# A change to a kernel

A Trainium2 kernel in raw Bass. Each change is traced through the code before it is run; then its result is given, and at the end why.

## The inputs

The reference program's inputs, by name, type and shape:

~~~text
x: float32 [2, 64, 1024]
ctx_4096: float32 [2, 1024, 1024]
L0_xattn_x1_scale: float32 [1]
L0_xattn_x1_zp: float32 [1]
L0_xattn_x2_scale: float32 [1]
L0_xattn_x2_zp: float32 [1]
L0_attn_in_proj_w: float32 [18560, 1024]
L0_attn_conv_w: float32 [10240, 1, 4]
L0_attn_conv_b: float32 [10240]
L0_attn_dt_bias: float32 [128]
L0_attn_A_log: float32 [128]
L0_attn_D: float32 [128]
L0_attn_norm_w: float32 [8192]
L0_attn_out_proj_w: float32 [1024, 8192]
L0_ffn_base_W: float32 [1024, 1024]
L0_ffn_router_W: float32 [8, 1024]
L0_ffn_lora_A: float32 [8, 1024, 16]
L0_ffn_lora_B: float32 [8, 16, 1024]
L1_xattn_W_lin1: float32 [128, 512]
L1_xattn_b_lin1: float32 [128]
L1_xattn_W_lin2: float32 [128, 512]
L1_xattn_b_lin2: float32 [128]
L1_xattn_W_conv1: float32 [64, 128]
L1_xattn_W_conv2: float32 [128, 128]
L1_xattn_W_conv3: float32 [64, 256]
L1_attn_weight: float32 [1024, 1024]
L1_attn_mask: int32 [1024, 1024]
L1_ffn_w12: float32 [2048, 1024]
L1_ffn_b12: float32 [2048]
L1_ffn_w3: float32 [1024, 1024]
L1_ffn_b3: float32 [1024]
~~~

## The kernel

This version passes the check below. Parts that the changes do not touch are left out, as marked.

~~~python
from contextlib import ExitStack
import concourse.bass as bass
from concourse import mybir
F32 = mybir.dt.float32
F16 = mybir.dt.float16
BF16 = mybir.dt.bfloat16
I32 = mybir.dt.int32
ALU = mybir.AluOpType
ACT = mybir.ActivationFunctionType
AX = mybir.AxisListType.X
P = 128
B, L, D = 2, 64, 1024
T = B * L
KC = D // P
HALF = 512
# ... lines 16 to 20 left out
NH, HD, NG, NS, CK = 128, 64, 8, 128, 4
# ... lines 22 to 27 left out
N = 1024
C = 64
NM = 4
WIN = 10
NHEAD = 4
CH = C // NHEAD
NT = N // P
BITS = 10
def fcopy(ap, dims, offset=0):
    return bass.AP(tensor=ap.tensor, offset=ap.offset + offset, ap=[list(ap.ap[0])] + [list(d) for d in dims])
class Kit:
# ... lines 39 to 42 left out
    def sem(self, name):
        return self.ctx.enter_context(self.nc.semaphore(name))
# ... lines 45 to 54 left out
def norm_vector(nc, v, k, n):
# ... lines 56 to 60 left out
    for i in range(2):
        cols = slice(i * HALF, (i + 1) * HALF)
        nc.vector.tensor_scalar(k.h[:, cols], k.x[:, cols], k.mv[:, 0:1], k.rstd[:, 0:1], ALU.subtract, ALU.mult).then_inc(n.stat, 1)
# ... lines 64 to 78 left out
def norm_copy_scalar(nc, act, k, n, banks=(0, 1)):
    act.wait_ge(n.turned, n.turns(1))
    nc.scalar.copy(k.hT[:, 0:4, :], k.ps[:, banks[0], :].rearrange("p (c t) -> p c t", t=P)).then_inc(n.copied, 1)
# ... lines 82 to 84 left out
def stage_quantised_product(nc, k, dr):
    CHUNKS, BUFS, KPC = 8, 8, 2
    with ExitStack() as ctx:
# ... lines 88 to 94 left out
        sc = k.sb("scales", [P, 4], F32, ctx)
# ... lines 96 to 101 left out
        s_x, s_sc, s_co = k.sem("q_x_in"), k.sem("q_scales_in"), k.sem("q_coords_in")
# ... lines 103 to 113 left out
        def _(sp):
            sp.dma_start(k.x[:, :], dr["x"]).then_inc(s_x, 16)
            for i, name in enumerate(("L0_xattn_x1_scale", "L0_xattn_x1_zp", "L0_xattn_x2_scale", "L0_xattn_x2_zp")):
                sp.dma_start(sc[:, i:i + 1], dr[name].partition_broadcast(P)).then_inc(s_sc, 16)
# ... lines 118 to 133 left out
        def _(pool):
            nc.gpsimd.memset(k.ident[:, :], 0.0).then_inc(s_const0, 1)
# ... lines 136 to 148 left out
        def _(v):
# ... lines 150 to 153 left out
            v.wait_ge(s_sc, 64)
            nc.vector.reciprocal(rec[:, 0:1], sc[:, 0:1]).then_inc(s_prm, 1)
            nc.vector.reciprocal(rec[:, 1:2], sc[:, 2:3]).then_inc(s_prm, 1)
            for i in range(2):
                nc.vector.tensor_scalar(off[:, i:i + 1], sc[:, 2 * i + 1:2 * i + 2], -1.0, QMID, ALU.mult, ALU.add).then_inc(s_prm, 1)
            nc.vector.tensor_tensor(s12[:, :], sc[:, 0:1], sc[:, 2:3], ALU.mult).then_inc(s_prm, 1)
            v.wait_ge(n.stat, n.stats(6))
            v.wait_ge(s_prm, 5)
            nc.vector.tensor_scalar(q1f, k.h[:, :], rec[:, 0:1], sc[:, 1:2], ALU.mult, ALU.add).then_inc(s_q1, 1)
# ... lines 163 to 165 left out
            nc.vector.tensor_scalar(q1[:, :], q1f, ROUND, ROUND + QMID, ALU.add, ALU.subtract).then_inc(s_q1, 1)
# ... lines 167 to 177 left out
            nc.vector.tensor_copy(k.coord[:, :], k.ps[:, 7, 0:B * 3 * NT]).then_inc(k.coord_ready, 1)
            for c in range(CHUNKS):
# ... lines 180 to 184 left out
                nc.vector.tensor_scalar(q2[:, b, kc:kc + KPC, :], buf, ROUND, ROUND + QMID, ALU.add, ALU.subtract).then_inc(s_q2, 1)
            v.wait_ge(s_mm, 1)
            v.wait_ge(s_q1, 9)
            for h in range(2):
                cols = slice(h * HALF, (h + 1) * HALF)
# ... lines 190 to 192 left out
            for h in range(2):
                cols = slice(h * HALF, (h + 1) * HALF)
# ... lines 195 to 201 left out
        def _(act):
# ... lines 203 to 206 left out
            for c in range(CHUNKS):
                if c == 2:
# ... lines 209 to 211 left out
                    for b in range(B):
                        nc.scalar.copy(q1z[:, b, :, b * L:(b + 1) * L], turned[:, :, b * L:(b + 1) * L]).then_inc(s_q1z, 1)
                buf = cbuf[c % BUFS]
                act.wait_ge(s_ctx[c % BUFS], 16 * (c // BUFS + 1))
                nc.scalar.activation(buf, buf, ACT.Identity, bias=sc[:, 3:4], scale=rec[:, 1:2]).then_inc(s_aff, 1)
        @block.tensor
        def _(pe):
            pe.wait_ge(s_const, 3)
            pe.wait_ge(s_co, 32)
            nc.tensor.transpose(k.ps[:, 7, 0:B * 3 * NT], crow[:, :], k.ident[0:B * 3 * NT, 0:B * 3 * NT]).then_inc(s_ct, 1)
# ... lines 222 to 242 left out
class SortKeys:
# ... lines 244 to 249 left out
    def link(self, ins):
        self.done += 1
        ins.then_inc(self.s_key, 1)
# ... lines 253 to 273 left out
        for var, order in enumerate(((0, 1, 2), (1, 0, 2))):
# ... lines 275 to 277 left out
    def transform(self, bits):
        vec, link = self.nc.vector, self.link
        X = [self.flat(1, i) for i in range(3)]
# ... lines 281 to 292 left out
    def finish(self):
        vec, w, link = self.nc.vector, self.w, self.link
        X = [self.flat(1, i) for i in range(3)]
# ... lines 296 to 317 left out
        vec.transpose(w.rows[:, :], self.k.keys[:, :]).then_inc(self.s_key, 1)
# ... lines 319 to 321 left out
def stage_mixer(nc, k, dr):
    TP = L + CK - 1
    NPAR = CK + 3
    G0 = 5
    with ExitStack() as ctx:
# ... lines 327 to 355 left out
        w.rows = sb("w_rows", [P, NM * B * NT])
        sem = lambda name: k.sem(f"m_{name}")
# ... lines 358 to 373 left out
        ps = k.ps
# ... lines 375 to 378 left out
        def _(sp):
# ... lines 380 to 382 left out
            def load_xg(g, q, first):
# ... lines 384 to 388 left out
                src = dr["w_in"][bass.ds(blk, 4)] if not first else dr["w_in"][blk:blk + 4]
                sp.dma_start(chunk(q), src.rearrange("j p c -> p j c")).then_inc(k.ring_in[q], 16)
            def load_out(g, h, first):
# ... lines 392 to 397 left out
                src = dr["w_out"][blk:blk + 4] if first else dr["w_out"][bass.ds(blk, 4)]
                sp.dma_start(chunk(4 + h), src.rearrange("j p c -> p j c")).then_inc(k.ring_in[4 + h], 16)
# ... lines 400 to 419 left out
            sp.dma_start(k.ring[:, 0:KC, :], dr["base_w"]).then_inc(k.moe_in, 16)
            sp.dma_start(k.ring[:, 8:10, :].rearrange("p a c -> p (a c)")[:, 0:KC * (ER + NE)], dr["lora_a_router"]).then_inc(k.moe_in, 16)
            sp.dma_start(k.ring[:, 10, :], dr["lora_b"]).then_inc(k.moe_in, 16)
        @block.tensor
        def _(pe):
            norm_tensor(nc, pe, k, n)
            pe.wait_ge(n.copied, n.copies)
            def project(weights, q, blocks):
                bank = q % 2
# ... lines 429 to 442 left out
            nc.tensor.transpose(ps[:, 2, P:2 * P], dta[:, :], k.ident[:, :]).then_inc(s_dtt, 1)
# ... lines 444 to 467 left out
            def group(g, first, final=False):
# ... lines 469 to 501 left out
                for h in range(GH):
                    for b in range(B):
                        rows = slice(b * L, (b + 1) * L)
# ... lines 505 to 518 left out
        def _(act):
# ... lines 520 to 528 left out
            def pad(bank, half):
                for b in range(B):
                    ins = nc.scalar.copy(xpad[:, 4 * half:4 * half + 4, b, CK - 1:TP],
                                         ps[:, bank, :].rearrange("p (j t) -> p j t", t=T)[:, :, b * L:(b + 1) * L])
                ins.then_inc(s_evac, 1)
# ... lines 534 to 554 left out
            def group(g, first, final=False):
# ... lines 556 to 574 left out
                for h in range(2):
# ... lines 576 to 578 left out
                    for j in range(4 * h, 4 * h + 4):
                        ins = nc.scalar.mul((xc if final else yn)[:, j, :], y[:, j, :], parg[:, j, CK + 2:CK + 3])
                    ins.then_inc(s_yn, 1)
# ... lines 582 to 589 left out
        def _(v):
# ... lines 591 to 619 left out
            def convolve(half, params, c):
                for i in range(CK):
# ... lines 622 to 624 left out
                    for j in range(4):
                        src, dst = xpad[:, 4 * half + j, :, tap:tap + L], xc[:, 4 * half + j, :].rearrange("p (b l) -> p b l", b=B)
                        if i == 0:
                            ins = vec.tensor_scalar(dst, src, params(j, tap), params(j, CK), ALU.mult, ALU.add)
                        else:
                            ins = vec.scalar_tensor_tensor(out=dst, in0=src, scalar=params(j, tap), in1=dst, op0=ALU.mult, op1=ALU.add)
                        ins.then_inc(s_cv, 1)
# ... lines 632 to 643 left out
            def rank(g):
                vec.tensor_copy(kcol[:, :], k.keys[:, bass.ds(g * NT, NT)]).then_inc(s_rk, 1)
# ... lines 646 to 659 left out
                vec.tensor_reduce(k.rank[:, bass.ds(g * NT, NT)], racc[:, :, :], AX, ALU.add).then_inc(s_rk, 1)
# ... lines 661 to 666 left out
            def after_out(g, bank=6):
# ... lines 668 to 671 left out
                for c in range(2):
                    cols = slice(c * HALF, (c + 1) * HALF)
                    vec.scalar_tensor_tensor(out=k.x[:, cols], in0=ps[:, bank + c, :], scalar=grs[:, 0:1], in1=k.x[:, cols],
                                             op0=ALU.mult, op1=ALU.add).then_inc(s_xup, 1)
            def group(g, first, final=False):
                if not first:
                    v.wait_ge(s_yn, 2 * g)
                vec.tensor_copy(parg[:, :, :].rearrange("p j c -> p (j c)"), par[:, bass.ds(g, 1), :].rearrange("p a c -> p (a c)")).then_inc(s_pg, 1)
# ... lines 680 to 693 left out
                vec.tensor_tensor(MT[:, :, :], decay[:, :, :], fcopy(gm[:, bass.ds(g, 1), :], [[0, GH], [1, L]]), ALU.mult).then_inc(s_M, 1)
# ... lines 695 to 698 left out
                for h in range(2):
                    v.wait_ge(s_xT, 2 * g + h + 1)
                    vec.tensor_tensor(xs[:, h * HALF:(h + 1) * HALF].rearrange("p (a d) -> p a d", d=HD),
                                      ps[:, 2 + h, :].rearrange("p (a d) -> p a d", d=HD),
                                      fcopy(dt_tok[:, bass.ds(g * GH + 8 * h, 8)], [[1, 8], [0, HD]]), ALU.mult).then_inc(s_xs, 1)
# ... lines 704 to 729 left out
        def _(pool):
            gp = nc.gpsimd
            gp.memset(tri_le[:, :], 1.0).then_inc(s_const0, 1)
            gp.memset(tri_gt[:, :], 0.0).then_inc(s_const0, 1)
            gp.memset(tri_s[:, :], 1.0).then_inc(s_const0, 1)
            gp.memset(ones[:, :], 1.0).then_inc(s_const, 1)
            gp.memset(xpad[:, :, :, :], 0.0).then_inc(s_const, 1)
# ... lines 737 to 740 left out
            for b in range(B):
                rows, cols = slice(b * L, (b + 1) * L), slice(b * L, (b + 1) * L)
# ... lines 743 to 745 left out
                gp.memset(tri_gt[rows, cols], 1.0).then_inc(s_const, 1)
# ... lines 747 to 750 left out
            def scaled_steps(g, first):
# ... lines 752 to 755 left out
                gp.tensor_tensor(seg_rhs[:, :, :], fcopy(adt_tok[:, bass.ds(g * GH, GH)], [[1, GH], [0, L]]),
                                 fcopy(tri_le[:, :], [[0, GH], [1, L]]), ALU.mult).then_inc(s_rhs, 1)
            def load_keys(g, first):
# ... lines 759 to 762 left out
                pool.dma_start(krow[:, :], bass.AP(tensor=row.tensor, offset=row.offset, ap=[[0, P], [1, N]])).then_inc(s_krow, 16)
                pool.dma_start(mchunk[:, :], dr["mask_t"][bass.ds(g * P, P), :]).then_inc(s_mch, 16)
            def gated(g, first):
                for h in range(2):
# ... lines 767 to 770 left out
                    gp.tensor_tensor(half(y), half(z), half(sgate), ALU.mult).then_inc(s_y, 1)
                pool.wait_ge(s_ysq, g + 1)
                for i, n in enumerate((4, 2, 1)):
# ... lines 774 to 776 left out
                    gp.tensor_tensor(flat(0), flat(0), flat(n), ALU.add).then_inc(s_sq, 1)
            pool.wait_ge(s_ext, 2)
            gp.partition_all_reduce(w.allmax[:, :], w.ext[:, :], P, bass.bass_isa.ReduceOp.max).then_inc(s_allmax, 1)
# ... lines 780 to 785 left out
            for q in range(4):
                pool.dma_start(bass.AP(tensor=keyd.tensor, offset=keyd.offset + q * row, ap=[[P, row], [row * P, 2], [1, row]]),
                               w.rows[q * row:(q + 1) * row, :].rearrange("c (a p) -> c a p", a=2)).then_inc(s_kd, 16)
# ... lines 789 to 799 left out
def stage_lora_experts(nc, k, dr):
    SCALING = 2.0
    with ExitStack() as ctx:
        sb = lambda name, shape, dt=F32: k.sb(name, shape, dt, ctx)
        prob, nmax, esum, ersum = sb("prob", [P, NE]), sb("nmax", [P, 1]), sb("esum", [P, 1]), sb("ersum", [P, 1])
        gt, eq, before = sb("gt", [P, NE, NE]), sb("eq", [P, NE, NE]), sb("before", [P, NE, NE])
        place, wsel = sb("place", [P, NE]), sb("wsel", [P, NE])
        mid, midT = sb("mid", [P, ER]), sb("midT", [P, T])
        sem = lambda name: k.sem(f"e_{name}")
# ... lines 809 to 811 left out
        ps = k.ps
# ... lines 813 to 818 left out
        def _(pe):
# ... lines 820 to 831 left out
            nc.tensor.transpose(ps[:, 5, 0:P], mid[:, :], k.ident[:, :]).then_inc(s_mt, 1)
            pe.wait_ge(s_mc, 1)
            for c in range(2):
                nc.tensor.matmul(ps[:, 3 + c, :], midT[:, :], k.ring[:, 10, c * HALF:(c + 1) * HALF], start=False, stop=True).then_inc(s_out, 1)
            hold_clock(nc, k, 7, 2 * HOLD)
        @block.scalar
        def _(act):
# ... lines 839 to 843 left out
            nc.scalar.copy(midT[:, :], ps[:, 5, 0:P]).then_inc(s_mc, 1)
            load_root(nc, k)
        @block.vector
        def _(v):
# ... lines 848 to 851 left out
            def link(ins):
                done[0] += 1
                ins.then_inc(s_r, 1)
# ... lines 855 to 877 left out
            vec.tensor_tensor(mid[:, :].rearrange("p (e r) -> p e r", e=NE), ps[:, 2, 0:ER].rearrange("p (e r) -> p e r", e=NE),
                              fcopy(wsel[:, :], [[1, NE], [0, RANK]]), ALU.mult).then_inc(s_r, 1)
            one_hots(range(4, PERMS))
            for c in range(2):
                cols = slice(c * HALF, (c + 1) * HALF)
                v.wait_ge(s_out, c + 1)
                vec.tensor_tensor(k.x[:, cols], ps[:, 3 + c, :], k.x[:, cols], ALU.add).then_inc(s_x, 1)
# ... lines 885 to 892 left out
def stage_sparse_linear_and_ffn(nc, k, dr, out):
    MB = D // P
    with ExitStack() as ctx:
# ... lines 896 to 900 left out
        sem = lambda name: k.sem(f"f_{name}")
# ... lines 902 to 905 left out
        ps = k.ps
        block = ctx.enter_context(nc.Block())
        @block.sync
        def _(sp):
# ... lines 910 to 916 left out
            for c in range(2):
                sp.wait_ge(s_fin, c + 1)
                sp.dma_start(out.rearrange("b l d -> (b l) d")[:, c * HALF:(c + 1) * HALF], k.x[:, c * HALF:(c + 1) * HALF]).then_inc(s_store, 16)
# ... lines 920 to 969 left out
        def _(v):
            norm_vector(nc, v, k, n5)
            norm_copy_vector(nc, v, k, n5)
            for c in range(2):
                cols = slice(c * HALF, (c + 1) * HALF)
                v.wait_ge(s_sp, c + 1)
                nc.vector.tensor_tensor(k.x[:, cols], ps[:, 2 + c, :], k.x[:, cols], ALU.add).then_inc(s_x, 1)
# ... lines 977 to 986 left out
            for c in range(2):
                cols = slice(c * HALF, (c + 1) * HALF)
                v.wait_ge(s_out, c + 1)
                nc.vector.tensor_tensor(k.x[:, cols], ps[:, 6 + c, :], k.x[:, cols], ALU.add).then_inc(s_fin, 1)
STEP, TRIO = 24, 3
STEPS = -(-N // STEP)
LEAD = WIN // 2
ROWS = TRIO * WIN
COLS = STEP * WIN
LASTN = N - LEAD - (STEPS - 1) * STEP + LEAD
REG = LASTN - LEAD
# ... lines 998 to 1000 left out
PERMS = 10
PRODUCTS = NM * B * NT
PHASES = 4
FIRST = 2 * PHASES
LAST = 3
TURN_LAG, PV_LAG, LINEAR_LAG, REDUCE_LAG = 2, 4, 5, 6
SCALE = 256.0
# ... lines 1008 to 1014 stand in the diff
def perm_buffer(layer, j):
    return (j if layer == 1 else PRODUCTS - 1 - j) % PERMS
class CloudConstants:
    def __init__(self, k):
        self.iota = k.sb("iota", [P, N], F16)
        self.X = [k.sb(f"X{u}", [P, 4, STEP // TRIO * 32], F16) for u in range(2)]
# ... lines 1021 to 1023 left out
        self.f16 = k.sb("f16", [P, N + STEP], F16)
        self.WC = [k.sb("WC1", [P, 3, P], BF16), k.sb("WC2", [P, 2, P], BF16)]
        self.lin_n, self.lin_c = k.sb("lin_n", [P, 2, 2, P], F32), k.sb("lin_c", [P, 2, NM, P], F32)
        self.conv, self.blin = k.sb("conv_t", [P, 2, P], F32), k.sb("b_lin", [P, 2, 1], F32)
        self.filled, self.shaped = k.sem("c_filled"), k.sem("c_shaped")
def cloud_constants(nc, pool, k, c):
    gp = nc.gpsimd
    for whole in (c.X[0], c.X[1], c.PP[0], c.PP[1], c.conv_d, c.blocks, c.f16, c.WC[0], c.WC[1]):
        gp.memset(whole[(slice(None),) * len(whole.shape)], 0.0).then_inc(c.filled, 1)
    gp.memset(c.rows_u[:, :], 1.0).then_inc(c.filled, 1)
    gp.memset(c.cols_v[:, :, :], -FAR).then_inc(c.filled, 1)
    gp.iota(c.iota[:, :], [[1, N]], base=0, channel_multiplier=0, allow_small_or_imprecise_dtypes=True).then_inc(c.filled, 1)
    pool.wait_ge(c.filled, 12)
    for q in range(4):
        gp.memset(c.blocks[32 * q:32 * q + 32, 32 * q:32 * q + 32], 1.0).then_inc(c.filled, 1)
    pool.wait_ge(c.filled, 16)
    made = 0
    for r in range(2):
        half = slice(r * C, (r + 1) * C)
        for m, cnt, value in ((c.rows_u[half, :].rearrange("p (s i) -> p s i", i=32), 4, 1.0), (c.cols_v[half, :, :], SLOTS, FAR)):
            gp.affine_select(out=m, in_=m, compare_op=ALU.is_ge, fill=0.0, base=0, pattern=[[0, cnt], [1, m.shape[2]]],
                             channel_multiplier=-WIN).then_inc(c.shaped, 1)
            pool.wait_ge(c.shaped, made + 1)
            gp.affine_select(out=m, in_=m, compare_op=ALU.is_ge, fill=0.0, base=WIN - 1, pattern=[[0, cnt], [-1, m.shape[2]]],
                             channel_multiplier=WIN).then_inc(c.shaped, 1)
            pool.wait_ge(c.shaped, made + 2)
            gp.affine_select(out=m, in_=m, compare_op=ALU.is_ge, fill=value, base=30, pattern=[[0, cnt], [0, m.shape[2]]],
                             channel_multiplier=-1).then_inc(c.shaped, 1)
            pool.wait_ge(c.shaped, made + 3)
            gp.affine_select(out=m, in_=m, compare_op=ALU.is_ge, fill=0.0, base=31, pattern=[[0, cnt], [0, m.shape[2]]],
# ... lines 1054 to 1056 left out
class Cloud:
    def __init__(self, k, ctx):
        sb = lambda name, shape, dt=F32: k.sb(name, shape, dt, ctx)
        made = k.cloud
        self.iota, self.X, self.PP, self.rows_u, self.cols_v = made.iota, made.X, made.PP, made.rows_u, made.cols_v
        self.conv_d, self.blocks, self.f16, self.WC = made.conv_d, made.blocks, made.f16, made.WC
        slots = lambda first, count: k.ring[:, first:first + count, :].rearrange("p a n -> p (a n)")
        self.perm = k.perm
# ... lines 1065 to 1070 stand in the diff
        self.fTr = k.ring[:, 0:4, :]
        self.S = [sb(f"S{u}", [P, 2 * SLOTS, ROWS]) for u in range(2)]
        self.mx = [sb(f"mx{u}", [P, 2 * SLOTS]) for u in range(2)]
        self.den = [sb(f"den{u}", [P, 2 * SLOTS]) for u in range(2)]
        self.PT = [sb(f"PT{u}", [P, 4, 2 * SLOTS, 32, 2], F16) for u in range(2)]
        self.PC = [sb(f"P_turned{u}", [P, 2 * SLOTS, 32, 2], F16) for u in range(2)]
        self.XR = [x.rearrange("p (s d) -> p s d", s=SLOTS) for x in (slots(7 + u // 2, 1).bitcast(F16)[:, u % 2 * N:(u % 2 + 1) * N] for u in range(PHASES))]
        self.OT = [sb(f"OT{u}", [P, 2, B, COLS]) for u in range(2)]
        self.step_sems = [k.sem(f"c_{i}") for i in ("X", "scores", "max", "shifted", "exp", "den", "P", "P_high", "P_low", "P_turned",
# ... lines 1080 to 1087 stand in the diff
        self.conv_2, self.flag = sb("conv3_last", [P, C]), sb("block_flags", [P, KC * 32])
        self.conv3_in = k.sem("conv3_in")
        self.WN = sb("WN", [P, 2, B, P])
        self.wparts, self.wrest = sb("WC_parts", [P, 3, P], BF16), sb("WC_rest", [P, P])
def stage_cloud_layer(nc, k, dr, c, layer):
    O = C * layer
    nb = 1 if layer == 1 else B
    with ExitStack() as ctx:
        sem = lambda name: k.sem(f"c{layer}_{name}")
# ... lines 1097 to 1109 stand in the diff
        def placed(it, ph):
            before = (layer - 1) * (STEPS - STEPS // 2 if ph % 2 == 0 else STEPS // 2)
            return it * 32 + 64 * before + (64 if ph % 2 == 0 else 32)
        s_end, s_std = sem("end"), sem("std")
        if layer == 1:
# ... lines 1115 to 1119 left out
        turns = n.turns if n else lambda count: count
        WC = c.WC[layer - 1]
        src = k.h if layer == 1 else c.f1
        ps = k.ps
        xt = [ps[:, bank, :].bitcast(F16) for bank in XT_BANK]
        block = ctx.enter_context(nc.Block())
        def walk(eng, body):
            for it in range(FIRST):
                body(it, lambda lag, it=it: (it - lag, (it - lag) % PHASES))
            with eng.Fori(FIRST // PHASES, (STEPS - LAST) // PHASES) as four:
# ... lines 1130 to 1135 left out
        after = lambda it, lag: not isinstance(it, int) or it >= lag
        @block.sync
        def _(sp):
            if layer == 1:
                for u in range(2):
                    sp.dma_start(c.PT[u][:, :, :, :, :].rearrange("p q s i w -> p q (s i w)"), fcopy(c.X[u][:, 0, :], [[0, 4], [1, N]])).then_inc(s_zero, 16)
            if layer == 1:
                sp.dma_start(c.conv_2[:, :], dr["conv3_last"]).then_inc(c.conv3_in, 16)
                for b in range(B):
                    rows = slice(b * C, (b + 1) * C)
                    sp.dma_start(c.conv_d[rows, :, rows], dr["conv3_diag"]).then_inc(c.conv3_in, 16)
            if layer == 1:
# ... lines 1148 to 1162 stand in the diff
                u = ph % 2
                sp.wait_ge(s_turned, t0 + it + 1)
                if draining(it):
                    sp.wait_ge(s_PV, t0 + it - 1)
                for q in range(4):
                    quad = slice(32 * q, 32 * q + 32)
# ... lines 1169 to 1171 left out
        def _(pe):
            hold_clock(nc, k, 5, HOLD)
            def weight_products():
# ... lines 1175 to 1178 left out
                for m in range(NM):
                    nc.tensor.matmul(ps[:, 6, 2 * O:3 * O], lin_c[:, m, :], conv[:, 0:O], start=m == 0, stop=m == NM - 1)
                nc.tensor.matmul(ps[:, 6, 3 * P:3 * P + 1], conv[:, :], blin[:, :], start=True, stop=True).then_inc(s_wp, 1)
# ... lines 1182 to 1184 left out
            if layer == 1:
                norm_tensor(nc, pe, k, n)
            else:
                for i in halves:
                    for j in range(4):
# ... lines 1190 to 1220 stand in the diff
            else:
                pe.wait_ge(s_both, 16 * 2 * B)
            def scores(it, ph):
                if not inside(it):
                    return
                pe.wait_ge(s_X, t0 + it + 1)
                if after(it, 1):
                    pe.wait_ge(s_sub, t0 + it)
                X = c.X[ph % 2]
                for r in range(2):
                    half = slice(r * C, (r + 1) * C)
                    nc.tensor.matmul(ps[:, S_BANK + r, 0:COLS], c.rows_u[half, :], c.cols_v[half, :, :].rearrange("p s i -> p (s i)"),
                                     start=True, stop=False)
                for slot in range(SLOTS):
                    ab, G = slot // 2, slot % 2
                    for q in range(4):
                        at = (G * 4 + q) * 32
                        for r in range(2):
                            half = slice(r * C, (r + 1) * C)
                            mm = nc.tensor.matmul(ps[32 * q:32 * q + 32, S_BANK + r, slot * ROWS:(slot + 1) * ROWS], X[half, ab, at:at + 32],
                                                  X[half, ab, at:at + ROWS], start=False, stop=slot == SLOTS - 1)
                mm.then_inc(s_S, 1)
            def rows(it, ph):
                if not inside(it):
# ... lines 1245 to 1252 stand in the diff
                mm.then_inc(s_xt, 1)
            def weighted_rows(it, ph):
                if not inside(it):
                    return
                pe.wait_ge(s_PT[ph % 2], placed(it, ph))
# ... lines 1258 to 1261 left out
                for slot in range(SLOTS):
                    at = slot % 4 * 4 * ROWS
                    for part in range(2):
                        for r in range(2):
                            half = slice(r * C, (r + 1) * C)
                            mm = nc.tensor.matmul(ps[half, O_BANK + slot // 4, at:at + 4 * ROWS], XR[:, slot, half], PT[:, :, r * SLOTS + slot, 0:ROWS, part],
                                                  start=part == 0, stop=part == 1)
                mm.then_inc(s_PV, 1)
            def linear(it, ph):
# ... lines 1271 to 1276 left out
                if layer == 1:
                    centre = fcopy(c.f16[:, bass.ds(it * STEP + LEAD, STEP)], [[1, STEP], [0, WIN]])
                else:
                    centre = fcopy(c.both[:, 0, bass.ds(it * STEP + LEAD, STEP)], [[N + STEP, B], [1, STEP], [0, WIN]])
# ... lines 1281 to 1290 left out
            def step(it, lagged):
                scores(*lagged(0))
                rows(*lagged(0))
# ... lines 1294 to 1298 left out
            if layer == 2:
                pe.wait_ge(c.conv3_in, 16 * (1 + B))
                pe.wait_ge(s_sub, t0 + STEPS)
                for half in range(2):
                    cols = slice(half * HALF, (half + 1) * HALF)
                    nc.tensor.matmul(ps[:, half, :], c.conv_d[:, 0, :], k.h[:, cols], start=True, stop=False)
                    mm = nc.tensor.matmul(ps[:, half, :], c.conv_d[:, 1, :], c.f1[:, cols], start=False, stop=False)
# ... lines 1306 to 1309 left out
        def _(act):
            sc = nc.scalar
            if layer == 1:
                norm_scalar(nc, act, k, n)
            for made, half in enumerate(halves):
                act.wait_ge(s_turn, turns(made + 1))
                sc.mul(c.spl[:, 0, 4 * half:4 * half + 4, :], ps[:, half, :].rearrange("p (c t) -> p c t", t=P), SCALE).then_inc(s_spl, 1)
            if n:
# ... lines 1318 to 1334 stand in the diff
                act.wait_ge(s_PV, t0 + it + 1)
                if after(it, 2):
                    act.wait_ge(s_H, t0 + it - 1)
                sc.copy(c.OT[ph % 2][:, :, :, :].rearrange("p a b n -> p a (b n)"), ps[:, O_BANK:O_BANK + 2, 0:2 * COLS]).then_inc(s_O, 1)
            def copy_rows(it, ph):
# ... lines 1340 to 1342 left out
                sc.copy(c.XR[ph][:, :, :].rearrange("p s d -> p (s d)"), xt[ph % 2]).then_inc(s_XR, 1)
            def high_part(it, ph):
# ... lines 1345 to 1349 left out
                sc.copy(c.PP[ph % 2][:, :, 0:ROWS, 0], c.S[ph % 2][:, :, :]).then_inc(s_hi, 1)
            def exponentials(it, ph):
# ... lines 1352 to 1355 left out
                sc.activation(S, S, ACT.Exp, scale=float((NM * CH) ** -0.5)).then_inc(s_E, 1)
# ... lines 1357 to 1362 left out
            for b in range(nb):
                act.wait_ge(s_end, nb)
                sc.activation(c.stdb[:, b:b + 1], c.mvb[:, b, 1:2], ACT.Sqrt, bias=k.eps[:, 0:1]).then_inc(s_std, 1)
        @block.vector
        def _(v):
# ... lines 1368 to 1370 left out
            def second_part(at, whole, first, made):
                v.wait_ge(s_spl, spl0 + made)
                vec.scalar_tensor_tensor(out=at, in0=whole, scalar=SCALE, in1=first, op0=ALU.mult, op1=ALU.subtract).then_inc(s_wc, 1)
            def weights():
                v.wait_ge(s_wp, wp0 + 1)
                for b in range(B):
                    at = b * C if layer == 1 else 0
                    vec.tensor_copy(c.WN[:, :, b, at:at + O], ps[:, 6, 0:2 * O].rearrange("p (a o) -> p a o", a=2)).then_inc(s_wc, 1)
                vec.tensor_copy(c.cb[:, :], ps[:, 6, 3 * P:3 * P + 1]).then_inc(s_wc, 1)
                rest = ps[:, 6, 2 * O:3 * O]
                for s in range(3):
                    if s:
                        v.wait_ge(s_wc, wc0 + 2 + B + 2 * s)
                        vec.tensor_tensor(c.wrest[:, 0:O], rest, c.wparts[:, s - 1, 0:O], ALU.subtract).then_inc(s_wc, 1)
                        rest = c.wrest[:, 0:O]
                        v.wait_ge(s_wc, wc0 + 3 + B + 2 * s)
                    vec.tensor_copy(c.wparts[:, s, 0:O], rest).then_inc(s_wc, 1)
                v.wait_ge(s_wc, wc0 + 2 + B + 1 + 5)
                for b in range(B):
                    rows = slice(b * C, (b + 1) * C)
                    if layer == 1:
                        vec.tensor_copy(WC[rows, :, b * C:(b + 1) * C], c.wparts[rows, :, 0:O]).then_inc(s_wc, 1)
                    else:
                        vec.tensor_copy(WC[rows, 0:2 - b, :], c.wparts[rows, b:3:2, 0:O]).then_inc(s_wc, 1)
            for made, half in enumerate(halves):
# ... lines 1396 to 1402 stand in the diff
                    weights()
                if layer == 1 and j == 4 * NT:
# ... lines 1405 to 1411 stand in the diff
                for i in range(LEAD):
                    vec.tensor_copy(c.pre[:, :, i, 0:i + LEAD + 1], c.fsT[:, :, 0:i + LEAD + 1]).then_inc(s_fs, 1)
                    if i < LEAD - 1:
                        vec.tensor_copy(c.pre[:, :, i, i + LEAD + 1:WIN], ends(i + LEAD, [[0, WIN - i - LEAD - 1]])).then_inc(s_fs, 1)
            def reduce(it, ph):
# ... lines 1417 to 1420 left out
                cols = LASTN * WIN if last else COLS
                raw = c.f1[:, None, :] if layer == 1 else c.f2[:, :, :]
                H = ps[:, H_BANK + ph % 2, 0:nb * COLS].rearrange("p (b n) -> p b n", b=nb)
                for b in range(nb):
                    st = c.stats[:, b, it, :] if isinstance(it, int) else c.stats[:, b, bass.ds(it, 1), :].rearrange("p a s -> p (a s)")
                    vec.bn_stats(st, H[:, b, 0:cols])
                win = H.rearrange("p b (n j) -> p b n j", j=WIN)
                if last:
                    vec.tensor_reduce(raw[:, :, N - REG:N], win[:, :, 0:REG, :], AX, ALU.max)
                    ins = vec.tensor_reduce(raw[:, :, 0:LEAD], win[:, :, REG:LASTN, :], AX, ALU.max)
                else:
                    ins = vec.tensor_reduce(raw[:, :, bass.ds(it * STEP + LEAD, STEP)], win, AX, ALU.max)
                ins.then_inc(s_red, 1)
            def shift(it, ph):
# ... lines 1435 to 1444 left out
                vec.tensor_tensor(S[:, :, :].rearrange("p (r s) i -> p r s i", r=2), scores,
                                  fcopy(c.mx[u][:, :], [[SLOTS, 2], [1, SLOTS], [0, ROWS]]), ALU.subtract).then_inc(s_sub, 1)
# ... lines 1447 to 1476 left out
            vec.tensor_scalar(c.shift[:, 0:nb], c.mvb[:, 0:nb, 0], c.cb[:, 0:1], c.cb[:, 0:1], ALU.add, ALU.subtract).then_inc(s_end, 1)
# ... lines 1478 to 1481 left out
            for b in range(nb):
                vec.tensor_scalar(raws[b], raws[b], c.shift[:, b:b + 1], c.rsb[:, b:b + 1], ALU.subtract, ALU.mult).then_inc(s_end, 1)
            for b in range(nb):
                v.wait_ge(s_end, nb + 3 + b)
                vec.scalar_tensor_tensor(out=raws[b], in0=raws[b], scalar=0.2, in1=raws[b], op0=ALU.mult, op1=ALU.max).then_inc(s_end, 1)
            v.wait_ge(s_end, 3 * nb + 2)
        @block.gpsimd
        def _(pool):
# ... lines 1490 to 1504 stand in the diff
                u = ph % 2
                if after(it, 2):
                    pool.wait_ge(s_xt, t0 + it - 1)
                start, point, trio = [[c.W, 4], [1, WIN]], [[N, 4], [0, WIN]], lambda dims, cnt, step: [dims[0], [TRIO * step, cnt], [step, TRIO], dims[1]]
# ... lines 1509 to 1515 stand in the diff
                ins = gp.tensor_tensor(fcopy(c.X[u][:, 0, 0:1], full(cnt)),
                                       fcopy(c.fsT[:, 0, bass.ds(it * STEP, 1)], trio(start, cnt, 1)),
                                       fcopy(c.fTr[:, 0, bass.ds(it * STEP + LEAD, 1)], trio(point, cnt, 1)), ALU.subtract)
                if last:
                    gp.memset(c.X[u][:, :, LASTN // TRIO * 32 + LASTN % TRIO * WIN:], 0.0)
                    for i in range(cnt * TRIO, LASTN):
                        at = i // TRIO * 32 + i % TRIO * WIN
                        n0 = it * STEP + LEAD + i if i < REG else i - REG
                        near = c.fsT[:, :, n0 - LEAD:n0 - LEAD + WIN] if i < REG else c.pre[:, :, n0, :]
                        ins = gp.tensor_tensor(c.X[u][:, :, at:at + WIN], near, fcopy(c.fTr[:, 0, n0:n0 + 1], [[N, 4], [0, WIN]]), ALU.subtract)
                ins.then_inc(s_X, 1)
            def normalise(it, ph):
# ... lines 1528 to 1531 left out
                gp.tensor_tensor(S, S, fcopy(c.den[ph % 2][:, :], [[1, 2 * SLOTS], [0, ROWS]]), ALU.mult).then_inc(s_P, 1)
            def low_part(it, ph):
                if not inside(it):
                    return
                PP = c.PP[ph % 2]
                pool.wait_ge(s_hi, t0 + it + 1)
                gp.tensor_tensor(PP[:, :, 0:ROWS, 1], c.S[ph % 2][:, :, :], PP[:, :, 0:ROWS, 0], ALU.subtract).then_inc(s_lo, 1)
            def step(it, lagged):
# ... lines 1540 to 1546 stand in the diff
                pool.wait_ge(k.wt_in, 16)
                w = k.wt[:, :, :].rearrange("p k (n j) -> p (k n) j", j=32)
                gp.tensor_tensor(w, w, fcopy(c.flag[:, :], [[1, KC * 32], [0, 32]]), ALU.mult)
def stage_cloud_output(nc, k, dr, c):
    with ExitStack() as ctx:
        sb = lambda name, shape, dt=F32: k.sb(name, shape, dt, ctx)
        res = c.fsg[:, 0:NT // 2, :].rearrange("p t d -> p (t d)")
        stats, mv, std, rs = sb("o_stats", [P, 2, 6]), sb("o_mv", [P, 2]), sb("o_std", [P, 1]), sb("o_rs", [P, 1])
        sem = lambda name: k.sem(f"o_{name}")
        s_h, s_st, s_std, s_x = (sem(i) for i in ("h", "stat", "std", "x"))
        ps = k.ps
        block = ctx.enter_context(nc.Block())
        @block.tensor
        def _(pe):
            for half in range(2):
                cols = slice(half * HALF, (half + 1) * HALF)
                for b in range(B):
                    mm = nc.tensor.matmul(ps[b * C:(b + 1) * C, half, :], c.conv_2[:, :], c.f2[:, b, cols], start=False, stop=True)
# ... lines 1565 to 1567 left out
        def _(act):
            act.wait_ge(s_st, 3)
            nc.scalar.activation(std[:, :], mv[:, 1:2], ACT.Sqrt, bias=k.eps[:, 0:1]).then_inc(s_std, 1)
        @block.vector
        def _(v):
            vec = nc.vector
            for half in range(2):
                v.wait_ge(s_h, half + 1)
                vec.bn_stats(stats[:, half, :], ps[:, half, :]).then_inc(s_st, 1)
            v.wait_ge(s_st, 2)
            vec.bn_aggr(mv[:, :], stats[:, :, :]).then_inc(s_st, 1)
            v.wait_ge(s_std, 1)
            vec.reciprocal(rs[:, :], std[:, :]).then_inc(s_st, 1)
            v.wait_ge(s_st, 4)
            for half in range(2):
                cols = slice(half * HALF, (half + 1) * HALF)
                vec.tensor_scalar(res[:, cols], ps[:, half, :], mv[:, 0:1], rs[:, 0:1], ALU.subtract, ALU.mult).then_inc(s_st, 1)
            v.wait_ge(s_st, 6)
            vec.scalar_tensor_tensor(out=res[:, :], in0=res[:, :], scalar=0.2, in1=res[:, :], op0=ALU.mult, op1=ALU.max).then_inc(s_st, 1)
            v.wait_ge(s_st, 7)
            for half in range(2):
                cols = slice(half * HALF, (half + 1) * HALF)
                vec.tensor_tensor(k.x[:, cols], res[:, cols], k.x[:, cols], ALU.add).then_inc(s_x, 1)
# ... lines 1591 to 1599 left out
def host_layout(inp, np):
# ... lines 1601 to 1624 left out
    for layer, perm in ((1, (2, 0, 3, 1)), (2, (1, 3, 0, 2))):
# ... lines 1626 to 1632 left out
    d["conv3_diag"] = w[:2 * C].reshape(2, C, C).transpose(1, 0, 2)
    d["conv3_last"] = w[2 * C:]
    return {n: np.ascontiguousarray(v) for n, v in d.items()}
def build(nc, dr, out):
    with ExitStack() as ctx:
# ... lines 1638 to 1641 left out
        k.ident = k.sb("ident", [P, P], F32)
# ... lines 1643 to 1650 left out
        k.coord = k.sb("coord", [P, B * 3 * NT], F32)
        k.keys = k.sb("keys", [P, NM * B * NT], F32)
        k.rank = k.sb("rank", [P, NM * B * NT], F32)
        k.msum = k.sb("msum", [P, KC * 32], F32)
        k.ring_in = [k.sem(f"ring_in{i}") for i in range(6)]
        k.norm_stat, k.norm_std, k.norm_turned, k.norm_copied = (k.sem(f"norm_{i}") for i in ("stat", "std", "turned", "copied"))
        k.moe_in = k.sem("moe_in")
# ... lines 1658 to 1663 stand in the diff
        stage_quantised_product(nc, k, dr)
        stage_mixer(nc, k, dr)
        stage_lora_experts(nc, k, dr)
        stage_point_cloud(nc, k, dr)
        stage_sparse_linear_and_ffn(nc, k, dr, out)
def kernel(**inputs):
# ... lines 1670 to 1674 left out
    dr = {n: nc.dram_tensor(f"in_{n}", a.shape, mybir.dt.from_np(a.dtype), kind="ExternalInput").ap() for n, a in arrays.items()}
    out = nc.dram_tensor("out_0", (B, L, D), F32, kind="ExternalOutput").ap()
# ... lines 1677 to 1679 left out
~~~

## The check

Each version is built for the chip and then run in the instruction-level simulator with its race detector on. The run must end, and the outputs must be finite and agree with the reference within bounds. A version can fail by a data race, a semaphore race, a deadlock, NaN or inf, wrong values, a read of memory that it has not written, or a refusal by the build. The simulator fills memory that was never written with NaN and refuses most reads of bytes that still belong to an earlier tile.

## Change 1, to the kernel above

~~~diff
--- before.py
+++ after.py
@@ -1008,7 +1008,7 @@
 PARTS_AND_WEIGHTS = 2 + B + 1 + 5 + B
 def sort_order(layer, j):
     j = j if layer == 1 else PRODUCTS - 1 - j
-    return j // (NM * NT), j // NT % NM, j % NT
+    return j % B, j // (B * NT), j // B % NT
 def rank_column(layer, j):
     b, m, t = sort_order(layer, j)
     return (m * B + b) * NT + t
@@ -1065,6 +1065,7 @@
         self.spl = slots(9, 1).bitcast(F16).rearrange("p (s t c) -> p s t c", s=2, t=NT)
         self.both = sb("f16_both", [P, B, N + STEP], F16)
         self.fsg = slots(7, 2).rearrange("p (t d) -> p t d", t=NT)
+        self.sorted = [k.ring[:, 7 + u, :] for u in range(2)]
         self.W = N + WIN - 1 - LEAD
         self.fsT = sb("sortedT", [P, 4, self.W])
         self.pre = sb("first_windows", [P, 4, LEAD, WIN])
@@ -1080,8 +1081,9 @@
                                                     "X_turned", "X_rows", "PV", "O", "H", "reduced")]
         self.placed = [k.sem(f"c_P_placed{u}") for u in range(2)]
         self.order_sems = [k.sem(f"c_{i}") for i in ("split", "f16", "weight_products", "parts_and_weights", "centre_copied", "perm",
-                                                     "ordered", "rows", "sorted_turned", "sorted_copied", "windows")]
+                                                     "ordered", "sorted_rows", "placed_sorted", "placed_head", "placed_tail", "windows")]
         self.stats = sb("stats", [P, B, STEPS, 6])
+        self.rows_kept, self.kept = k.rows_kept, k.sem("c_rows_kept")
         self.mvb, self.stdb, self.rsb, self.shift, self.cb = sb("mvb", [P, B, 2]), sb("stdb", [P, B]), sb("rsb", [P, B]), sb("shift", [P, B]), sb("cb", [P, 1])
         self.f1, self.f2 = k.ring[:, 4, :], k.ring[:, 5:7, :]
         self.lin_n, self.lin_c, self.conv, self.blin = made.lin_n, made.lin_c, made.conv, made.blin
@@ -1097,13 +1099,15 @@
         if layer == 1:
             s_zero = sem("placed_zeros")
         s_turn = k.norm_turned if layer == 1 else sem("turned")
-        s_spl, s_f16, s_wp, s_wc, s_cc, s_perm, s_ord, s_row, s_st, s_sc, s_fs = c.order_sems
-        spl0, f160, wp0, wc0, cc0, perm0, ord0, row0, st0, sc0, fs0 = ((layer - 1) * i for i in (
-            2, 2, 1, PARTS_AND_WEIGHTS, 16 * B * NHEAD * NM, PRODUCTS - PERMS, PRODUCTS, B * NM, 8, 8, 2 * LEAD))
-        order = [sort_order(layer, j)[:2] for j in range(0, PRODUCTS, NT)]
+        s_spl, s_f16, s_wp, s_wc, s_cc, s_perm, s_ord, s_row, s_sc, s_head, s_tail, s_fs = c.order_sems
+        spl0, f160, wp0, wc0, cc0, perm0, ord0, row0, sc0, head0, tail0, fs0 = ((layer - 1) * i for i in (
+            2, 2, 1, PARTS_AND_WEIGHTS, 16 * 2 * NM, PRODUCTS - PERMS, NM * NT, 2 * NM, 16 * 8 * (NM - 1), 16 * 8, 16 * 8, 2 * LEAD))
+        methods = [sort_order(layer, j)[1] for j in range(0, PRODUCTS, B * NT)]
         halves = (0, 1) if layer == 1 else (1, 0)
-        batches = (order[0][0], order[-1][0])
-        turned_order = [(half, a) for half in range(2) for a in range(2)]
+        heads = [(b, a, r) for b in range(B) for a in range(2) for r in range(2)]
+        def place_sorted(eng, i, b, a, r, cols):
+            at, to = b * C + (a * 2 + r) * CH, r * C + methods[i] * CH
+            return eng.dma_start(c.fsT[to:to + CH, a * B + b, cols], c.sorted[i % 2][at:at + CH, cols])
         (s_X, s_S, s_max, s_sub, s_E, s_den, s_P, s_hi, s_lo, s_turned, s_xt, s_XR, s_PV, s_O, s_H, s_red) = c.step_sems
         t0 = STEPS * (layer - 1)
         s_PT = c.placed
@@ -1148,15 +1152,30 @@
                 sp.wait_ge(n.stat, n.stats(6))
             for a in range(2):
                 for b in range(B):
-                    for r in range(2):
-                        for m in range(NM):
-                            at, to = b * C + (a * 2 + r) * CH, r * C + m * CH
-                            sp.dma_start(c.fTr[to:to + CH, a * B + b, :], src[at:at + CH, :]).then_inc(s_cc, 16)
+                    at, to = b * C + a * 2 * CH, (a * B + b) * 2 * CH
+                    sp.dma_start(c.rows_kept[to:to + 2 * CH, :], src[at:at + 2 * CH, :]).then_inc(c.kept, 16)
+            sp.wait_ge(c.kept, 64 * layer)
+            for r in range(2):
+                for m in range(NM):
+                    to = r * C + m * CH
+                    sp.dma_start(c.fTr[to:to + CH, :, :],
+                                 bass.AP(tensor=c.rows_kept.tensor, offset=c.rows_kept.offset + r * CH * N,
+                                         ap=[[N, CH], [2 * CH * N, 2 * B], [1, N]])).then_inc(s_cc, 16)
             if layer == 2:
                 sp.wait_ge(s_f16, f160 + 2)
                 for to in range(2):
                     for b in range(B):
                         sp.dma_start(c.both[to * C:(to + 1) * C, b, :], c.f16[b * C:(b + 1) * C, :]).then_inc(s_both, 16)
+            for i in range(NM - 1):
+                sp.wait_ge(s_row, row0 + 2 * (i + 1))
+                for b, a, r in heads:
+                    place_sorted(sp, i, b, a, r, slice(0, N)).then_inc(s_sc, 16)
+            sp.wait_ge(s_row, row0 + 2 * NM - 1)
+            for b, a, r in heads[:4]:
+                place_sorted(sp, NM - 1, b, a, r, slice(0, HALF)).then_inc(s_head, 16)
+            sp.wait_ge(s_row, row0 + 2 * NM)
+            for b, a, r in heads:
+                place_sorted(sp, NM - 1, b, a, r, slice(HALF, N)).then_inc(s_tail, 16)
             def place(it, ph):
                 if not inside(it):
                     return
@@ -1190,31 +1209,28 @@
                         mm = nc.tensor.transpose(ps[:, i, j * P:(j + 1) * P], src[:, (4 * i + j) * P:(4 * i + j + 1) * P], k.ident[:, :])
                     mm.then_inc(s_turn, 1)
             hold_clock(nc, k, 5, 2 * HOLD)
-            for i, (b, m) in enumerate(order):
+            for i in range(NM):
+                bank = 2 * ((i + 1) % 2)
                 if i >= 2:
-                    pe.wait_ge(s_row, row0 + i - 1)
+                    pe.wait_ge(s_row, row0 + 2 * (i - 1))
                 for at in range(NT):
-                    j = i * NT + at
+                    j = (i * NT + at) * B
                     t = sort_order(layer, j)[2]
                     if i == 0 and at in (0, NT // 2):
                         pe.wait_ge(s_wc, wc0 + (1 if at == 0 else 2))
+                    if i == 1 and at == 0:
+                        pe.wait_ge(s_wc, wc0 + 2)
                     if j >= PERMS:
-                        pe.wait_ge(s_perm, perm0 + j - PERMS + 1)
-                    for pt in range(NT):
+                        pe.wait_ge(s_perm, perm0 + j - PERMS + B)
+                    for half in range(2):
                         for s in range(2):
-                            mm = nc.tensor.matmul(ps[:, (i + halves[0]) % 2, pt * C:(pt + 1) * C], c.perm[:, perm_buffer(layer, j), pt * P:(pt + 1) * P],
-                                                  c.spl[:, s, t, b * C:(b + 1) * C], start=at + pt + s == 0,
-                                                  stop=at == NT - 1 and pt == NT - 1 and s == 1)
+                            for x in range(B):
+                                b = sort_order(layer, j + x)[0]
+                                mm = nc.tensor.matmul(ps[b * C:(b + 1) * C, bank + half, :], c.spl[:, s, t, b * C:(b + 1) * C],
+                                                      c.perm[:, perm_buffer(layer, j + x), half * HALF:(half + 1) * HALF],
+                                                      start=at + s == 0, stop=at == NT - 1 and s == 1)
                     mm.then_inc(s_ord, 1)
-                if i % NM == NM - 1:
-                    pe.wait_ge(s_row, row0 + i + 1)
-                    for n_turned, (half, a) in enumerate(turned_order):
-                        g = i // NM * 4 + n_turned
-                        if g >= 2:
-                            pe.wait_ge(s_sc, sc0 + g - 1)
-                        for j in range(4):
-                            mm = nc.tensor.transpose(ps[:, 2 + g % 2, j * P:(j + 1) * P], c.fsg[:, 4 * half + j, a * P:(a + 1) * P], k.ident[:, :])
-                        mm.then_inc(s_st, 1)
+            pe.wait_ge(s_row, row0 + 2 * NM)
             pe.wait_ge(s_wc, wc0 + PARTS_AND_WEIGHTS)
             if layer == 1:
                 pe.wait_ge(s_f16, f160 + 2)
@@ -1245,8 +1261,6 @@
                     return
                 if after(it, 2):
                     pe.wait_ge(s_XR, t0 + it - 1)
-                elif it == 0:
-                    pe.wait_ge(s_sc, sc0 + 8)
                 for slot in range(SLOTS):
                     ab, G = slot // 2, slot % 2
                     mm = nc.tensor.transpose(xt[ph % 2][:, slot * P:(slot + 1) * P], c.X[ph % 2][:, ab, G * P:(G + 1) * P], k.identh[:, :])
@@ -1318,17 +1332,17 @@
                 act.wait_ge(n.stat, n.stats(6))
             sc.copy(c.f16[:, 0:N], src[:, :]).then_inc(s_f16, 1)
             sc.copy(c.f16[:, N:N + LEAD], src[:, 0:LEAD]).then_inc(s_f16, 1)
-            for i, (b, m) in enumerate(order):
+            for i in range(NM):
+                bank = 2 * ((i + 1) % 2)
                 act.wait_ge(s_ord, ord0 + NT * (i + 1))
-                if i == NM:
-                    act.wait_ge(s_st, st0 + 4)
-                sc.mul(fcopy(c.fsg[:, :, m * CH:], [[2 * P, NT], [C, NHEAD], [1, CH]]),
-                       ps[:, (i + halves[0]) % 2, :].rearrange("p (t h c) -> p t h c", t=NT, h=NHEAD), 1 / SCALE).then_inc(s_row, 1)
-                if i % NM == NM - 1:
-                    for n_turned, (half, a) in enumerate(turned_order):
-                        g = i // NM * 4 + n_turned
-                        act.wait_ge(s_st, st0 + g + 1)
-                        sc.copy(c.fsT[:, a * B + b, half * HALF:(half + 1) * HALF], ps[:, 2 + g % 2, :]).then_inc(s_sc, 1)
+                if i >= 2:
+                    act.wait_ge(s_sc, sc0 + 16 * 8 * (i - 1))
+                for half in range(2):
+                    sc.mul(c.sorted[i % 2][:, half * HALF:(half + 1) * HALF], ps[:, bank + half, :], 1 / SCALE).then_inc(s_row, 1)
+                    if i == NM - 1 and half == 0:
+                        act.wait_ge(s_row, row0 + 2 * NM - 1)
+                        for b, a, r in heads[4:]:
+                            place_sorted(act, i, b, a, r, slice(0, HALF)).then_inc(s_head, 16)
             def unload(it, ph):
                 if not inside(it):
                     return
@@ -1396,7 +1410,7 @@
                 second_part(c.spl[:, 1, 4 * half:4 * half + 4, :], ps[:, half, :].rearrange("p (c t) -> p c t", t=P),
                             c.spl[:, 0, 4 * half:4 * half + 4, :], made + 1)
             for j in range(PERMS, PRODUCTS):
-                v.wait_ge(s_ord, ord0 + j - PERMS + 1)
+                v.wait_ge(s_ord, ord0 + (j - PERMS) // B + 1)
                 at = rank_column(layer, j)
                 vec.tensor_scalar(c.perm[:, perm_buffer(layer, j), :], c.iota[:, :], k.rank[:, at:at + 1], None, ALU.is_equal).then_inc(s_perm, 1)
                 if j == 3 * NT:
@@ -1405,7 +1419,9 @@
                     v.wait_ge(s_sum, 1)
                     vec.tensor_scalar(c.flag[:, :], ps[:, 7, 0:KC * 32], 0.0, None, ALU.is_gt)
             def edges():
-                v.wait_ge(s_sc, sc0 + 8)
+                v.wait_ge(s_sc, layer * 16 * 8 * (NM - 1))
+                v.wait_ge(s_head, head0 + 16 * 8)
+                v.wait_ge(s_tail, tail0 + 16 * 8)
                 row = c.W
                 ends = lambda at, dims: fcopy(c.fsT[:, 0, at:], [[row, 4]] + dims)
                 vec.tensor_copy(c.fsT[:, :, N:row], ends(N - 1, [[0, row - N]])).then_inc(s_fs, 1)
@@ -1490,15 +1506,9 @@
             gp = nc.gpsimd
             if layer == 1:
                 pool.wait_ge(s_zero, 32)
-            pool.wait_ge(s_cc, cc0 + 16 * B * NHEAD * NM)
-            def first_differences():
-                for landed, a, count, b in ((4, 0, 2, batches[0]), (5, 0, 1, batches[1]), (6, 1, 1, batches[1])):
-                    pool.wait_ge(s_sc, sc0 + landed)
-                    ab = a * B + b
-                    ins = gp.tensor_tensor(fcopy(c.X[0][:, ab, :], [[B * STEP // TRIO * 32, count], [32, STEP // TRIO], [WIN, TRIO], [1, WIN]]),
-                                           fcopy(c.fsT[:, ab, :], [[B * c.W, count], [TRIO, STEP // TRIO], [1, TRIO], [1, WIN]]),
-                                           fcopy(c.fTr[:, ab, LEAD:], [[B * N, count], [TRIO, STEP // TRIO], [1, TRIO], [0, WIN]]), ALU.subtract)
-                ins.then_inc(s_X, 1)
+            pool.wait_ge(s_cc, cc0 + 16 * 2 * NM)
+            pool.wait_ge(s_sc, sc0 + 16 * 8 * (NM - 1))
+            pool.wait_ge(s_head, head0 + 16 * 8)
             def differences(it, ph):
                 if not inside(it):
                     return
@@ -1509,7 +1519,7 @@
                 full = lambda cnt: [[STEP // TRIO * 32, 4], [32, cnt], [WIN, TRIO], [1, WIN]]
                 last = isinstance(it, int) and it == STEPS - 1
                 if isinstance(it, int) and it == 2:
-                    pool.wait_ge(s_sc, sc0 + 8)
+                    pool.wait_ge(s_tail, tail0 + 16 * 8)
                 if last:
                     pool.wait_ge(s_fs, fs0 + 2 * LEAD)
                 cnt = REG // TRIO if last else STEP // TRIO
@@ -1540,7 +1550,7 @@
                 normalise(*lagged(0))
                 differences(*lagged(-2))
                 low_part(*lagged(0))
-            first_differences()
+            differences(0, 0)
             differences(1, 1)
             walk(pool, step)
             if layer == 2:
@@ -1658,6 +1668,7 @@
         k.coord_ready = k.sem("coord_ready")
         k.ps = ctx.enter_context(nc.psum_tensor("ps", [P, 8, HALF], F32))
         k.lin_in, k.wt_in, k.w3_in = k.sem("lin_in"), k.sem("wt_in"), k.sem("w3_in")
+        k.rows_kept = nc.dram_tensor("cloud_rows", [P, N], F32).ap()
         k.cloud = CloudConstants(k)
         k.ring, k.wt = k.sb("ring", [P, 16, D], F32), k.sb("wt", [P, KC, D], F32)
         k.perm = k.ring[:, 16 - PERMS // 2:16, :].rearrange("p a n -> p (a n)").bitcast(F16).rearrange("p (u n) -> p u n", n=N)
~~~

### Trace

1. Hunks in order.
 - `sort_order` becomes `j % B, j // (B * NT), j // B % NT`.
 - `self.sorted` names ring slots 7 and 8.
 - `order_sems` grows to 12 names, and `kept` and the DRAM buffer `rows_kept` are added.
 - The bases change: `ord0` 32, `sc0` 384, `head0` and `tail0` 128, `cc0` 128 in layer 2; `row0` stays 8.
 - SP stages features through `rows_kept` into `fTr`, then copies `sorted` into `fsT`.
 - PE swaps the operands of the sorting matmul, uses banks 2,3 and 0,1, and drops the transposes.
 - ACT evacuates into `sorted` and issues four head DMAs.
 - Vector waits on `(j - PERMS) // B + 1`; `edges` waits on `s_sc`, `s_head` and `s_tail`.
 - Pool uses `differences(0, 0)`.

2. Are the product order and perm buffers consistent? PRODUCTS is 4*2*8 = 64. Layer 1: j=0,1 give b=0,1, m=0, t=0; j=30,31 give m=1, t=7; j=63 gives b=1, m=3, t=7. Layer 2 mirrors with 63-j, so j=0 gives b=1, m=3, t=7. Layer 2's first ten products are layer 1's 63..54, held in buffers (63-j)%10, the ones layer 1 left. `methods` is 0,1,2,3 and then 3,2,1,0, as needed.

3. Perm waits. PE at j=10 waits `perm0 + 2`, both members of the pair; at j=62, `perm0 + 54`. Vector at j=10 and 11 waits `ord0 + 1`, the pair (0,1) that used buffers 0 and 1; at j=63 it waits `ord0 + 27`, the pair (52,53), and buffer 3 belonged to 53. `mm.then_inc(s_ord, 1)` sits on the pair's last matmul, and TensorE matmuls complete in program order. The counts agree, and no cycle appears.

4. Matmul legality and result. `c.spl[:, s, t, b*C:(b+1)*C]` is [128,64] F16 stationary and the perm half is [128,512] F16 moving. The output is 64 partitions by 512 fp32, one bank. The result is channel by sorted position, which is the transposed sort. The Trainium skill's PSUM page says a `first_mm` clears a bank on the quadrants written. b=0 writes quadrants 0,1 and b=1 writes 2,3, and `start=at + s == 0` occurs once for each bank and half. Neither group clears the other.

5. PSUM reuse. i=0 uses banks 2,3 and i=1 uses 0,1. Banks 0,1 held the turned features; `if i == 1 and at == 0` waits `wc0 + 2`, after Vector's reads, which themselves follow ACT's through `s_spl`. i=2 waits `row0 + 2`, i=3 waits `row0 + 4`: each evacuation has finished. After the loop PE waits `row0 + 8`, so the removed `elif it == 0` wait for the xt banks is replaced. At at=4 the spl half is covered by `wc0 + 2`; layer 2 starts at t=7 with halves (1,0), which also matches.

6. `rows_kept`. Rows (a*B+b)*32 for ab = 0..3 cover 0..127, so nothing is unwritten. SP waits `64 * layer`, equal to four DMAs per layer, before reading. The read AP has row r*16+ch+32*ab, matching the old `(a * 2 + r) * CH`. Eight DMAs give 128 = `16 * 2 * NM`. This wait is for the full total, so it is sound.

7. `fsT` placement. Source row b*64+(2a+r)*16 goes to r*64+m*16, plane a*B+b, the same mapping as the transposes gave. Counts: 3*8*16 = 384 on `s_sc`, (4+4)*16 = 128 on `s_head`, 128 on `s_tail`. The final waits in `edges` and Pool match them.

8. Does `XR` overwrite `sorted` too soon? XR[0], XR[1] lie in slot 7, whose reader i=2 is covered by Pool's 384 wait before `s_X`. XR[2] is slot 8 columns 0..511, covered by `s_head`. XR[3] is columns 512..1023, covered by the `s_tail` wait at it=2. The chain `s_X`, scores, `s_xt` and ACT carries the order. `differences(0, 0)` reads only head columns. These accesses hold.

9. Do the intermediate `s_sc` waits prove what they need? SP runs:
 `sp.wait_ge(s_row, row0 + 2 * (i + 1))`, then eight `place_sorted(...).then_inc(s_sc, 16)`.
 For i=0 it waits 2 and issues eight DMAs reading slot 7. For i=1 it waits 4 and issues eight more reading slot 8. No SP wait on `s_sc` stands between. ACT at i=0 and i=1 has no `s_sc` wait, so `s_row` reaches 4 regardless of DMA completion.
 At i=2 ACT executes `act.wait_ge(s_sc, sc0 + 16 * 8 * (i - 1))`, value 128 in layer 1, then writes slot 7. Sixteen DMAs may be in flight, with 256 increments possible. Engine increments of the second batch can fill 128 while one DMA of the first still reads slot 7.

10. Could the single SP queue close that? The Trainium skill's DMA page says completion is not FIFO per issuing engine, and warns about two in-flight DMAs sharing one semaphore. These DMAs span 16 partitions each, but descriptors finishing in order is still not promised. `s_ord >= 24` gives real time but depends on PE and perms, not on the copies. So no printed line closes it.

11. Later trip: i=2's batch is issued after `row0 + 6`, which ACT reaches after its 128 wait. ACT at i=3 waits 256, while batches 1 and 2 may both be pending: total possible 384. The same ambiguity recurs, with slot 8 at stake. Layer 2 repeats it at 512 and 640.

12. Remaining places. `s_head` takes increments from SP and ACT, but every wait asks for all 128 of a layer. `s_tail` likewise. ACT's `s_row` wait at 7 follows its own mul before its DMAs; SP has the same wait. SP's `s_f16` wait in layer 2 precedes the sort DMAs, and ACT produces `s_f16` before its loop, so there is no deadlock. SBUF tiles do not grow; `fsg` remains for the output stage.

13. Weighing: values, counts and PSUM use hold. The one open place is ACT's partial wait on `s_sc`, which increments of different batches can meet; its consequence is an overwrite of `sorted` under a DMA read. The semaphore ambiguity is met first, in layer 1 at i=2. The forecast is a semaphore race, with the remaining doubt whether the detector treats same-queue DMAs as ordered.

Verdict before the run: it fails with a semaphore race (chance of passing: 32 in 100).

### Result

The version failed with a semaphore race.

~~~text
SemaphoreRace: Activation (I-5252) waits for semaphore $215 c_placed_sorted >= 128, which can be met by SP (I-2835) (incremented it to 16), SP (I-2836) (incremented it to 32), SP (I-2837) (incremented it to 48), SP (I-2838) (incremented it to 64), SP (I-2839) (incremented it to 80), SP (I-2840) (incremented it to 96), SP (I-2841) (incremented it to 112), SP (I-2842) (incremented it to 128) and also by SP (I-2844) (incremented it to 144), SP (I-2845) (incremented it to 160), SP (I-2846) (incremented it to 176), SP (I-2847) (incremented it to 192), SP (I-2848) (incremented it to 208), SP (I-2849) (incremented it to 224), SP (I-2850) (incremented it to 240), SP (I-2851) (incremented it to 256): on hardware the wait may pass after either.
~~~

## Trying a fix

Step 9 found it: `c_placed_sorted` is `s_sc`; I-2835 to I-2842 are the first eight copies, I-2844 to I-2851 the second eight, and I-5252 waits for 128. SP must see each batch land before issuing the next; this also mends step 11's waits in both layers.

~~~diff
--- before.py
+++ after.py
@@ -1169,4 +1169,6 @@
             for i in range(NM - 1):
                 sp.wait_ge(s_row, row0 + 2 * (i + 1))
+                if i:
+                    sp.wait_ge(s_sc, sc0 + 16 * 8 * i)
                 for b, a, r in heads:
                     place_sorted(sp, i, b, a, r, slice(0, N)).then_inc(s_sc, 16)
~~~

Every increment of a later batch now follows the full count of the earlier one, so ACT's waits at 128 and 256, and at 512 and 640 in layer 2, each have one meaning. No cycle appears: the first two evacuations need no `s_sc`, and SP waits only for copies already issued. Totals and memory stay as they were. The remaining risk is a second fault hidden behind this early stop, in the head and tail copies or layer 2. Chance of passing: 80 in 100.

The patched version passed the check.

The pass confirms that with SP waiting for `sc0 + 16 * 8 * i` before batch `i`, the check finds no semaphore or data race and no second fault behind the first, and the order adds no deadlock; the patched version was not run on a chip. The patch cures the fault. It gives up the overlap of one batch of sorted copies with the next; the head and tail copies, waited on at their full totals, keep theirs. So the "must" of the try is too strong: a semaphore for each batch, waited on at its full count, would also give ACT's waits one meaning.

## Why change 1 failed

The Trainium skill's DMA page decides it: completion is not FIFO per issuing engine, and DMAs in flight on one semaphore can fill each other's count. A later increment is safe when it is ordered after the wait, or after the increments that the wait counted; here the second batch was ordered after neither. In the passing kernel `s_sc` was incremented by ACT's in-order copies, one each. On a chip the early overwrite of `sorted` could leave wrong rows in `fsT`.

The trace in hindsight. Step 9 decided it, and step 10 rightly refused the shared SP queue as an order. The recount of steps 3, 7 and 11 agrees: perm waits 2 and 54, totals 384, 128 and 128, later waits 256, 512 and 640.

The result settles the doubt of step 13 for this wait: the detector does not take the increments of these DMAs of one queue as landing in order. The ambiguities of step 11 at i=3 and in layer 2 are not named by the message. They follow from the same arithmetic, and the patched version has none of them. The overwrite itself was not shown by any run.

To carry over. When in-order engine increments are replaced by DMA increments on one semaphore, check each wait below the total already issuable: unless the next batch is issued only after that wait, or after the earlier batch is known complete, give each batch its own semaphore and wait for its full count.
